# A change to a kernel

A Trainium2 kernel in Tile for eight cores. Each change is traced through the code before it is run; then its result is given, and at the end why.

## The inputs

From the reference program:

~~~python
kernel_name = 'mk_flamingo_gated_d1_seqx_r4_3d3011'
~~~

The reference program's inputs, by name, type and shape, before any split over the cores:

~~~text
x: bfloat16 [4, 512, 512]
ctx_1024: bfloat16 [4, 512, 256]
g_xattn: bfloat16 [1]
g_ffn: bfloat16 [1]
L0_xattn_in_proj_w: bfloat16 [512, 256]
L0_xattn_conv_w: bfloat16 [512, 4]
L0_xattn_conv_b: bfloat16 [512]
L0_xattn_x_proj_w: bfloat16 [48, 512]
L0_xattn_dt_proj_w: bfloat16 [512, 16]
L0_xattn_dt_proj_b: bfloat16 [512]
L0_xattn_A_log: bfloat16 [512, 16]
L0_xattn_D: bfloat16 [512]
L0_ffn_Wr: bfloat16 [32, 512]
L0_ffn_U: bfloat16 [32, 512, 16]
L0_ffn_V: bfloat16 [32, 16, 512]
L0_ffn_attr: bfloat16 [32, 32]
L0_ffn_Wa: bfloat16 [1, 32]
~~~

## The kernel

This version passes the check below.

~~~python
import functools
from types import SimpleNamespace
from concourse import bass, mybir
from concourse.libnrt import (
    TRN2_NUM_CORES_PER_NODE,
    PhysicalAddress,
    get_dma_mask_from_physical,
    logical_to_physical_core_id,
)
from concourse.masks import make_identity
from concourse.kernels.custom_comms.operand import DstId, remote_transfer
F32 = mybir.dt.float32
BF = mybir.dt.bfloat16
ALU = mybir.AluOpType
AF = mybir.ActivationFunctionType
NODE = TRN2_NUM_CORES_PER_NODE
L = 512
NCH = 3
OFF = (0, 256, 384)
WID = (256, 128, 128)
TBS = (128, 64, 64)
N = 16
NH = 4
def input_shard_spec():
    b = ("core_a", "core_b")
    return {
        "x": (b, None, None),
        "ctx_1024": (b, None, None),
        "L0_xattn_dt_proj_w": ("hbm", None),
        "L0_xattn_dt_proj_b": ("hbm",),
        "L0_xattn_A_log": ("hbm", None),
        "L0_xattn_D": ("hbm",),
    }
def _engines(mask, k):
    out, m = 0, 0
    for e in range(16):
        if mask >> e & 1 and m < k:
            out |= 1 << e
            m += 1
    assert m == k, (mask, k)
    return out
@functools.cache
def _plan(node_id_4):
    phys_of = [logical_to_physical_core_id(lg, node_id_4, trn_type="TRN2") for lg in range(NODE)]
    progs = {}
    for lg, ps in enumerate(phys_of):
        base = lg - lg % 8
        rank = lg % 8
        me, mate, root = ps, phys_of[base + (rank ^ 1)], phys_of[base]
        m_mate = get_dma_mask_from_physical(ps, mate)
        e_mate = _engines(m_mate, 8)
        e_self = _engines(get_dma_mask_from_physical(ps, ps) & ~e_mate, 8)
        e_root = _engines(get_dma_mask_from_physical(ps, root), 8)
        progs[ps] = (rank, (me, e_self), (mate, e_mate), (root, e_root))
    return tuple(progs[ph] for ph in range(NODE))
def kernel(tc, ins, outs):
    engines = {mybir.EngineType.PE, mybir.EngineType.Activation, mybir.EngineType.DVE,
               mybir.EngineType.Pool, mybir.EngineType.SP}
    with (
        tc.sbuf_pool(name="const", bufs=1) as cp,
        tc.sbuf_pool(name="work", bufs=6) as wp,
        tc.sbuf_pool(name="small", bufs=2) as sp,
        tc.psum_pool(name="psA", bufs=2) as psA,
        tc.psum_pool(name="psB", bufs=3) as psB,
        tc.psum_pool(name="psY", bufs=1) as psY,
        tc.manual_schedule(engines=engines),
    ):
        _emit(tc, ins, outs[0], cp, wp, sp, psA, psB, psY)
def _emit(tc, ins, out, cp, wp, sp, psA, psB, psY):
    nc = tc.nc
    V, S, G, T, SY = nc.vector, nc.scalar, nc.gpsimd, nc.tensor, nc.sync
    x, ctx = ins["x"], ins["ctx_1024"]
    P = "L0_xattn_"
    n_arms = NODE if _plan(0) == _plan(1) else 4 * NODE
    U32 = mybir.dt.uint32
    def cst(shape, dt, name):
        return cp.tile(shape, dt, name=name)
    def pa(shape, dt=F32):
        return psA.tile(shape, dt, name="pa")
    def pbt(shape, dt=F32):
        return psB.tile(shape, dt, name="pb")
    ctx_s = cst([128, 4, 256], BF, "ctx_s")
    w_s = cst([128, 4, 256], BF, "w_s")
    xp_s = cst([48, 512], BF, "xp_s")
    cw_s = cst([128, 4, 4], BF, "cw_s")
    cb_s = cst([128, 4], BF, "cb_s")
    dtw_s = cst([128, 2, 16], BF, "dtw_s")
    dtb_s = cst([128, 2], BF, "dtb_s")
    al_s = cst([128, 2, 16], BF, "al_s")
    D_s = cst([128, 2], BF, "D_s")
    gx_s = cst([128, 2], BF, "gx_s")
    xz_s = cst([128, 2, 512], BF, "xz_s")
    xr_s = cst([128, NCH, 512], BF, "xr_s")
    U_s = cst([128, 4, 512], BF, "U_s")
    V_s = cst([128, 4, 512], BF, "V_s")
    wr_s = cst([32, 512], BF, "wr_s")
    at_s = cst([32, 32], BF, "at_s")
    wa_s = cst([32, 1], BF, "wa_s")
    scr = nc.dram_tensor("c_rows", [N, L], BF)
    scrB = nc.dram_tensor("b_diag", [128, 4 * 64 * N], BF)
    S.dma_start(out=w_s[:], in_=ins[P + "in_proj_w"][:, :].rearrange("(t p) d -> p t d", p=128))
    SY.dma_start(out=ctx_s[:], in_=ctx[0].rearrange("(t p) d -> p t d", p=128))
    S.dma_start(out=cw_s[:], in_=ins[P + "conv_w"][:, :].rearrange("(t p) k -> p t k", p=128))
    SY.dma_start(out=xp_s[:], in_=ins[P + "x_proj_w"][:, :])
    SY.dma_start(out=dtw_s[:], in_=ins[P + "dt_proj_w"][:, :].rearrange("(t p) k -> p t k", p=128))
    SY.dma_start(out=cb_s[:], in_=ins[P + "conv_b"][:].rearrange("(t p) -> p t", p=128))
    SY.dma_start(out=dtb_s[:], in_=ins[P + "dt_proj_b"][:].rearrange("(t p) -> p t", p=128))
    SY.dma_start(out=al_s[:], in_=ins[P + "A_log"][:, :].rearrange("(t p) k -> p t k", p=128))
    SY.dma_start(out=D_s[:], in_=ins[P + "D"][:].rearrange("(t p) -> p t", p=128))
    warm = cst([128, 512], BF, "warm")
    V.memset(warm[:].bitcast(U32), 0)
    hs = SY.partition_id() % 2
    for t in range(2):
        SY.dma_start(out=xz_s[:, t, :], in_=x[0, bass.ds(hs * 256 + t * 128, 128), :])
    SY.dma_start(out=scrB[:, :].rearrange("p (a f) -> p a f", a=8), in_=warm[:].unsqueeze(1).broadcast_to([128, 8, 512]))
    SY.dma_start(out=wr_s[:], in_=ins["L0_ffn_Wr"][:, :])
    SY.dma_start(out=at_s[:], in_=ins["L0_ffn_attr"][:, :])
    SY.dma_start(out=wa_s[:], in_=ins["L0_ffn_Wa"][:, :].rearrange("o a -> a o"))
    for c in range(NCH):
        SY.dma_start(out=xr_s[:TBS[c], c, :], in_=x[0, bass.ds(hs * TBS[c] + OFF[c], TBS[c]), :])
    Uv = ins["L0_ffn_U"][:, :, :].rearrange("s (t p) r -> p t s r", p=128)
    def load_u(t):
        SY.dma_start(out=U_s[:, t, :].rearrange("p (s r) -> p s r", r=16), in_=Uv[:, t])
    for t in range(4):
        load_u(t)
    ident = cst([128, 128], BF, "ident")
    make_identity(nc, ident[:])
    G.dma_start(out=gx_s[:, 0:1], in_=ins["g_xattn"][:].unsqueeze(0).broadcast_to([128, 1]))
    G.dma_start(out=gx_s[:, 1:2], in_=ins["g_ffn"][:].unsqueeze(0).broadcast_to([128, 1]))
    S.preload_act_table_set("silu_and_others")
    pw = pbt([128, 512])
    for i in range(7):
        T.matmul(pw[:], warm[:, 0:128], warm[:], start=True, stop=True)
    idS = cst([128, 64], BF, "idS")
    G.tensor_tensor(idS[:], ident[:, 0:64], ident[:, 64:128], ALU.add)
    idN = cst([128, 64, NH], BF, "idN")
    G.tensor_copy(idN[:], idS[:].unsqueeze(2).broadcast_to([128, 64, NH]))
    mhalf = cst([128, 2], F32, "mhalf")
    V.memset(mhalf[:], -0.5)
    mone = cst([128, 1], F32, "mone")
    V.memset(mone[:], -1.0)
    eps = cst([128, 1], F32, "eps")
    V.memset(eps[:], 1e-5)
    ncmean = cst([128, 128], BF, "ncmean")
    V.memset(ncmean[:], -1.0 / 512)
    xin = cst([128, 4, 3 + L], BF, "xin")
    V.memset(xin[:, :, 0:3], 0.0)
    Wrc = cst([128, 4, 33], BF, "Wrc")
    V.memset(Wrc[:, :, 32:33], -1.0 / 512)
    big = cst([128, 2], F32, "big")
    V.memset(big[:], 1.0e30)
    hv = V.partition_id() % 2
    hg = G.partition_id() % 2
    Gt0 = cst([128, 8, 512], BF, "Gt0")
    Gt1 = cst([128, 4, 512], BF, "Gt1")
    Gt2 = cst([128, 4, 512], BF, "Gt2")
    Gt = [Gt0[:], Gt1[:], Gt2[:]]
    ctxT = cst([128, 2, 512], BF, "ctxT")
    wT = cst([128, 2, 512], BF, "wT")
    xpT = cst([128, 4, 48], BF, "xpT")
    dtT = cst([16, 2, 128], BF, "dtT")
    W2T = cst([128, 4, 256], BF, "W2T")
    cwf = cst([128, 4, 4], F32, "cwf")
    cbf = cst([128, 4], F32, "cbf")
    cdg = cst([128, 4, 4, 128], BF, "cdg")
    dtbf = cst([128, 2], F32, "dtbf")
    Df = cst([128, 2], F32, "Df")
    tg = cst([128, 2], F32, "tg")
    u = cst([128, 4, L], BF, "u")
    uo = cst([128, 2, L], BF, "uo")
    sz = cst([128, 2, L], BF, "sz")
    xd = cst([N, L], BF, "xd")
    BT = cst([128, 4, N], BF, "BT")
    dgB = cst([128, 4, 2, 64, 8], BF, "dgB")
    dgH = cst([128, 4, 64, NH], BF, "dgH")
    dgG = cst([128, 2, 64, NH], BF, "dgG")
    nA = cst([128, 2, N], F32, "nA")
    delta = cst([128, 2, L], F32, "delta")
    duP = cst([128, 2, 4, 256], BF, "duP")
    G.memset(duP[:].rearrange("p a b c -> p (a b c)").bitcast(U32), 0)
    duT = cst([128, 2, 2, 4, 128], BF, "duT")
    Cb = cst([128, N, L], BF, "Cb")
    mn = cst([128, 2, L], F32, "mn")
    Ddg = cst([128, 2, 128], BF, "Ddg")
    def tr_w(eh):
        q = pa([128, 2, 256], BF)
        for t in range(2):
            for d in range(2):
                T.transpose(q[:, d, t * 128:(t + 1) * 128], w_s[:, 2 * eh + t, d * 128:(d + 1) * 128], ident[:])
        V.tensor_copy(wT[:, :, eh * 256:(eh + 1) * 256], q[:])
    for d in range(2):
        q = pbt([128, 512], BF)
        for t in range(4):
            T.transpose(q[:, t * 128:(t + 1) * 128], ctx_s[:, t, d * 128:(d + 1) * 128], ident[:])
        S.copy(ctxT[:, d, :], q[:])
    tr_w(0)
    G.tensor_copy(cwf[:, 1:4], cw_s[:, 1:4])
    V.tensor_copy(cwf[:, 0:1], cw_s[:, 0:1])
    def mk_cdg(e):
        eng = V if e < 1 else G
        for k in range(4):
            eng.tensor_scalar(cdg[:, e, k, :], ident[:], cwf[:, e, k:k + 1], 1.0, ALU.mult, ALU.mult)
    def in_proj(e):
        q = pbt([128, 512])
        for d in range(2):
            T.matmul(q[:], wT[:, d, e * 128:(e + 1) * 128], ctxT[:, d, :], start=d == 0, stop=d == 1)
        if e == 0:
            S.copy(xin[:, e, 3:], q[:])
        else:
            V.tensor_copy(xin[:, e, 3:], q[:])
    def conv(e):
        q = pbt([128, 512])
        for k in range(4):
            T.matmul(q[:], cdg[:, e, k, :], xin[:, e, k:k + L], start=k == 0, stop=k == 3)
        S.activation(u[:, e, :], q[:], AF.Silu, bias=cbf[:, e:e + 1])
    mk_cdg(0)
    in_proj(0)
    tr_w(1)
    G.tensor_copy(cbf[:], cb_s[:])
    in_proj(1)
    mk_cdg(1)
    mk_cdg(2)
    mk_cdg(3)
    G.tensor_copy(dtbf[:], dtb_s[:])
    G.tensor_copy(Df[:], D_s[:])
    q = pa([128, 4, 48], BF)
    for e in range(4):
        T.transpose(q[:, e, :], xp_s[:, e * 128:(e + 1) * 128], ident[0:48, 0:48])
    S.copy(xpT[:], q[:])
    q = pa([16, 2, 128], BF)
    for e in range(2):
        T.transpose(q[:, e, :], dtw_s[:, e, :], ident[:])
    S.copy(dtT[:], q[:])
    st6 = cst([128, 2, 6], F32, "st6")
    mvz = cst([128, 2, 2], F32, "mvz")
    rz = cst([128, 2], F32, "rz")
    nmz = cst([128, 2], F32, "nmz")
    mrz = cst([128, 2], F32, "mrz")
    sg = cst([128, 2, L], BF, "sg")
    def z_stats(t):
        V.bn_stats(st6[:, t, :], xz_s[:, t, :])
        V.bn_aggr(mvz[:, t, :], st6[:, t, :])
    def z_rstd():
        V.tensor_scalar(rz[:], mvz[:, :, 1], 1e-5, None, ALU.add)
        G.tensor_tensor(rz[:], rz[:], mhalf[:], ALU.pow)
        G.tensor_tensor(mrz[:], mvz[:, :, 0], rz[:], ALU.mult)
        G.tensor_scalar(nmz[:], mrz[:], -1.0, 1.0, ALU.mult, ALU.mult)
    def z_silu(t):
        S.activation(sg[:, t, :], xz_s[:, t, :], AF.Silu, scale=rz[:, t:t + 1], bias=nmz[:, t:t + 1])
    def z_scale(t):
        G.tensor_scalar(sz[:, t, :], sg[:, t, :], tg[:, 0:1], 1.0, ALU.mult, ALU.mult)
    z_stats(0)
    z_stats(1)
    z_rstd()
    in_proj(2)
    conv(0)
    in_proj(3)
    for k in range(2):
        q = pa([128, 2, 256])
        for j in range(2):
            T.matmul(q[:, j, :], xp_s[0:16, (2 * k + j) * 128:(2 * k + j + 1) * 128],
                     dtT[:].rearrange("p a b -> p (a b)"), start=True, stop=True)
        V.tensor_copy(W2T[:, 2 * k:2 * k + 2], q[:])
    S.activation(tg[:], gx_s[:], AF.Tanh)
    z_silu(0)
    conv(1)
    for e in range(2):
        G.tensor_scalar(Ddg[:, e, :], ident[:], Df[:, e:e + 1], 1.0, ALU.mult, ALU.mult)
    conv(2)
    z_silu(1)
    conv(3)
    S.preload_act_table_set("natural_log_exp_and_others")
    pd = {}
    H = [slice(0, 256), slice(256, 512)]
    def dt_mm(e):
        pd[e] = pa([128, L])
        for k in range(3):
            T.matmul(pd[e][:], W2T[:, k, e * 128:(e + 1) * 128], u[:, k, :], start=k == 0, stop=False, skip_group_check=True)
    def dt_mm_last(e):
        for c in range(2):
            T.matmul(pd[e][:, H[c]], W2T[:, 3, e * 128:(e + 1) * 128], u[:, 3, H[c]], start=False, stop=True, skip_group_check=True)
    def sp_min(e, sl, eng=V):
        eng.tensor_scalar(mn[:, e, sl], pd[e][:, sl], dtbf[:, e:e + 1], 60.0, ALU.add, ALU.min)
    def sp_act(e, sl):
        S.activation(mn[:, e, sl], mn[:, e, sl], AF.Exp)
        S.activation(mn[:, e, sl], mn[:, e, sl], AF.Ln, bias=1.0)
    sixty = cst([128, 1], F32, "sixty")
    G.memset(sixty[:], 60.0)
    s_b = cst([128, 2], F32, "s_b")
    G.tensor_scalar(s_b[:], dtbf[:], -1.0, 60.0, ALU.mult, ALU.add)
    def sp_relu(e, sl):
        S.activation(mn[:, e, sl], pd[e][:, sl], AF.Relu, scale=-1.0, bias=s_b[:, e:e + 1])
    def sp_act2(e, sl):
        S.activation(mn[:, e, sl], mn[:, e, sl], AF.Exp, scale=-1.0, bias=sixty[:])
        S.activation(mn[:, e, sl], mn[:, e, sl], AF.Ln, bias=1.0)
    def sp_max(e, sl):
        V.scalar_tensor_tensor(delta[:, e, sl], pd[e][:, sl], dtbf[:, e:e + 1], mn[:, e, sl], ALU.add, ALU.max)
    def mk_du(e, c, eng, hr):
        blk = slice(0, 4) if c is None else slice(2 * c, 2 * c + 2)
        sl = slice(0, L) if c is None else H[c]
        eng.tensor_tensor(
            duP[:, e, blk].rearrange("p i (q k) -> p i q k", k=64)[:, :, 0:4:3, :],
            delta[:, e, sl].rearrange("p (i h k) -> p i h k", h=2, k=64),
            u[:, bass.ds(hr * 2 + e, 1), sl].rearrange("p o (i h k) -> p (o i) h k", h=2, k=64), ALU.mult)
    qT = {}
    def tr_duT(e, c, al=pbt):
        qT[(e, c)] = q = al([128, 2, 2, 128], BF)
        for i in range(2):
            for h in range(2):
                T.transpose(q[:, h, i, :], duP[:, e, 2 * c + i, h * 128:(h + 1) * 128], ident[:])
    def cp_duT(e, c, eng):
        eng(duT[:, e, :, 2 * c:2 * c + 2], qT.pop((e, c))[:])
    def mk_dgH(c):
        for lb in range(2 * c, 2 * c + 2):
            V.tensor_tensor(dgH[:, lb], idN[:], BT[:, lb, 0:NH].unsqueeze(1).broadcast_to([128, 64, NH]), ALU.mult)
    def mk_dgG():
        for lb in range(2):
            G.tensor_tensor(dgG[:, lb], idN[:], BT[:, lb, NH:2 * NH].unsqueeze(1).broadcast_to([128, 64, NH]), ALU.mult)
    def diag(lb, n0, n1):
        if n1 <= NH:
            return dgH[:, lb, :, n0:n1]
        if n1 <= 2 * NH and lb < 2:
            return dgG[:, lb, :, n0 - NH:n1 - NH]
        return dgB[:, lb, n0 // 8, :, n0 % 8:n0 % 8 + n1 - n0]
    dt_mm(0)
    dt_mm_last(0)
    q = pbt([128, 4, N])
    for lb in range(4):
        for e in range(4):
            T.matmul(q[:, lb, :], u[:, e, lb * 128:(lb + 1) * 128], xpT[:, e, 16:32], start=e == 0, stop=e == 3)
    px16 = pbt([N, L])
    for e in range(4):
        T.matmul(px16[:], xpT[:, e, 32:48], u[:, e, :], start=e == 0, stop=e == 3)
    dt_mm(1)
    dt_mm_last(1)
    sp_min(0, H[0])
    sp_act(0, H[0])
    sp_min(0, H[1])
    V.tensor_copy(BT[:], q[:])
    for hf in range(2):
        SY.dma_start(
            out=bass.AP(tensor=scrB, offset=hf * 64 * 4 * 64 * N, ap=[[4 * 64 * N + 8, 64], [512, 8], [1, 8]]),
            in_=BT[hf * 64:(hf + 1) * 64].rearrange("p b (h n) -> p (b h) n", h=2))
    mk_dgH(0)
    S.activation(nA[:], al_s[:], AF.Exp)
    G.tensor_scalar(nA[:], nA[:], -1.0, 1.0, ALU.mult, ALU.mult)
    S.copy(xd[:], px16[:])
    sp_act(0, H[1])
    SY.dma_start(out=scr[:, :], in_=xd[:])
    def ld_diag(lb0, lb1, h):
        SY.dma_start(
            out=dgB[:, lb0:lb1, h].rearrange("p b l n -> p b (l n)"),
            in_=scrB[:, :].rearrange("p (b h f) -> p b h f", b=4, h=2)[:, lb0:lb1, h])
    def ld_c(n0, n1, sl):
        SY.dma_start(out=Cb[:, n0:n1, sl], in_=scr[n0:n1, sl].unsqueeze(0).broadcast_to([128, n1 - n0, sl.stop - sl.start]))
    ld_c(0, 4, H[0])
    ld_diag(0, 2, 1)
    ld_diag(2, 3, 1)
    ld_c(4, 8, H[0])
    ld_c(8, 12, slice(0, 384))
    ld_c(12, N, slice(0, 384))
    ld_diag(3, 4, 1)
    ld_diag(2, 4, 0)
    ld_c(0, 8, H[1])
    ld_c(8, N, slice(384, L))
    sp_max(0, H[0])
    mk_du(0, 0, V, hv)
    mk_dgH(1)
    G.tensor_copy(uo[:], u[:, bass.ds(hg * 2, 2), :])
    mk_dgG()
    for t in range(2):
        z_scale(t)
    SY.dma_start(out=V_s[:], in_=ins["L0_ffn_V"][:, :, :].rearrange("s r h -> (s r) h").rearrange("(t p) h -> p t h", p=128))
    units = [(0, n, 2, 0, 256) for n in range(0, 8, 2)]
    units += [(0, n, 1, 0, 384) for n in range(8, N)]
    units += [(1, n, 2, 0, 256) for n in range(0, N, 2)]
    units += [(0, n, 4, 256, 384) for n in range(0, 8, 4)]
    units += [(1, n, 4, 256, 384) for n in range(0, N, 4)]
    units += [(e, n, 4, 384, 512) for e in range(2) for n in range(0, N, 4)]
    NU = len(units)
    pbs, dAs, hcs = {}, {}, {}
    a0 = cst([128, 2, 2, N], F32, "a0")
    a0h = cst([128, 2, 2, N], BF, "a0h")
    hA = [cst([128, 8 + 8 * e, 256], BF, f"hA{e}") for e in range(2)]
    hD = cst([128, 8, 384], BF, "hD")
    dC = cst([128, 8, 128], F32, "dC")
    fresh = set()
    hC = [[cdg[:].rearrange("p a b c -> p (a b) c"), xin[:].rearrange("p a b -> p (a b)")[:, 0:N * 128].rearrange("p (a b) -> p a b", a=N)],
          [cst([128, N, 128], BF, f"hC1{k}")[:] for k in range(2)]]
    dH = [cst([128, 2, 8, 128], F32, "dH0"), cst([128, 2, N, 128], F32, "dH1")]
    def hid(e, n0, n1, lo):
        if lo > 256 or (lo and (e or n0 < 8)):
            return hC[e][OFF.index(lo) - 1][:, n0:n1, :]
        if e == 0 and n0 >= 8:
            return hD[:, n0 - 8:n1 - 8, :]
        return hA[e][:, n0:n1, :]
    dn = cst([128, 2, 2, N], F32, "dn")
    def carry_dn(e):
        V.tensor_tensor(dn[:, e], nA[:, e, :].unsqueeze(1).broadcast_to([128, 2, N]),
                        delta[:, e, OFF[1]:L:128].unsqueeze(2).broadcast_to([128, 2, N]), ALU.mult)
    def carry_a(e):
        S.activation(a0[:, e], dn[:, e], AF.Exp)
    def carry(e, k, n0, n1):
        lo = 0 if k == 0 or (e == 0 and n0 >= 8) else OFF[1]
        V.tensor_tensor(a0h[:, e, k, n0:n1], a0[:, e, k, n0:n1], hid(e, n0, n1, lo)[:, :, OFF[k + 1] - 1 - lo], ALU.mult)
    def cut_at(e, *cols):
        st = cols[1] - cols[0] if len(cols) > 1 else 1
        S.copy(delta[:, e, cols[0]:cols[-1] + 1:st], big[:, 0:len(cols)])
        fresh.update((e, col) for col in cols)
    def b_mm(i):
        e, n, cnt, lo, hi = units[i]
        w = hi - lo
        pbs[i] = q = pbt([128, 512])
        qv = q[:, 0:cnt * w].rearrange("p (j l) -> p j l", j=cnt)
        for lb in range(lo // 128, hi // 128):
            for h in range(2):
                o = lb * 128 - lo + h * 64
                if cnt == 1:
                    T.matmul(q[:, o:o + 64], duT[:, e, h, lb, :], diag(lb, n, n + 1).rearrange("p l n -> p (l n)"), start=True, stop=True)
                else:
                    T.matmul(qv[:, :, o:o + 64], duT[:, e, h, lb, :], diag(lb, n, n + cnt).rearrange("p l n -> p n l"),
                             start=True, stop=lo == 0, skip_group_check=True)
        if lo:
            T.matmul(qv[:, :, 0], ident[:], a0h[:, e, OFF.index(lo) - 1, n:n + cnt], start=False, stop=True, skip_group_check=True)
    def exps(i):
        e, n, cnt, lo, hi = units[i]
        if lo:
            return
        if cnt == 1:
            dAs[i] = d = wp.tile([128, 512], F32, name="dA", bufs=5)
            S.activation(d[:, 0:hi], delta[:, e, 0:hi], AF.Exp, scale=nA[:, e, n:n + 1])
        else:
            dAs[i] = d = wp.tile([128, 512], F32, name="dA", bufs=5)
            assert e == 0 or (1, 0) in fresh
            for j in range(2):
                S.activation(d[:, H[j]], delta[:, e, H[0]], AF.Exp, scale=nA[:, e, n + j:n + j + 1])
    def exps_hi(e, n):
        assert (e, 384) in fresh and (e == 0 or (e, 256) in fresh)
        S.activation(dH[e][:, :, n, :], delta[:, e, H[1]].rearrange("p (c l) -> p c l", c=2), AF.Exp, scale=nA[:, e, n:n + 1])
    def exps_c2(n):
        assert (0, 384) in fresh
        S.activation(dC[:, n - 8, :], delta[:, 0, OFF[2]:L], AF.Exp, scale=nA[:, 0, n:n + 1])
    def zero0(n):
        V.memset(dH[0][:, 0, n:n + 4, 0], 0.0)
        if n:
            fresh.add((0, 256))
    def scan(i):
        e, n, cnt, lo, hi = units[i]
        q = pbs.pop(i)
        w = hi - lo
        h = hid(e, n, n + cnt, lo).rearrange("p j l -> p (j l)")
        if lo == 0:
            d = dAs.pop(i)[:, 0:cnt * w]
        elif e == 0 and n >= 8:
            d = dC[:, n - 8:n - 4, :].rearrange("p j l -> p (j l)")
        else:
            assert (e, lo) in fresh or i == 20
            d = dH[e][:, OFF.index(lo) - 1, n:n + 4, :].rearrange("p j l -> p (j l)")
        for sl in H if e == 0 and cnt == 2 else [slice(0, cnt * w)]:
            V.tensor_tensor_scan(h[:, sl], d[:, sl], q[:, sl], 0.0, ALU.mult, ALU.add)
    def hcm(i):
        e, n, cnt, lo, hi = units[i]
        w = hi - lo
        hcs[i] = t = wp.tile([128, 512], BF, name="hc", bufs=6)
        G = nc.vector if i in (19, 25, NU - 1) else nc.gpsimd
        G.tensor_tensor(t[:, 0:cnt * w].rearrange("p (j l) -> p j l", j=cnt), hid(e, n, n + cnt, lo), Cb[:, n:n + cnt, lo:hi], ALU.mult)
    pys = {}
    left = {}
    def parts(i):
        e, n, cnt, lo, hi = units[i]
        return [(e, k) for k in range(NCH) if lo <= OFF[k] < hi]
    for i in range(NU):
        for ek in parts(i):
            left[ek] = left.get(ek, 0) + units[i][2]
    done_py = []
    def y_begin(e, c):
        if e == 0:
            t = psY.tile([128, L], F32, name="py0")
            T.matmul(t[:], Ddg[:, e, :], uo[:, e, :], start=True, stop=False, skip_group_check=True)
            for k in range(NCH):
                pys[(0, k)] = t[:, OFF[k]:OFF[k] + WID[k]]
            pys["all"] = t
        else:
            w = WID[c]
            t = psY.tile([128, w], F32, name="py1")
            T.matmul(t[:], Ddg[:, e, :], uo[:, e, OFF[c]:OFF[c] + w], start=True, stop=False, skip_group_check=True)
            pys[(e, c)] = t[:]
    def y_mm(i):
        e, n, cnt, lo, hi = units[i]
        w = hi - lo
        t = hcs.pop(i)
        ek = parts(i)
        for k in ek:
            if k not in pys:
                y_begin(*k)
            left[k] -= cnt
            if left[k] == 0:
                done_py.append(k)
        dst = pys["all"][:, lo:hi] if len(ek) > 1 else pys[ek[0]]
        for j in range(cnt):
            T.matmul(dst, ident[:], t[:, j * w:(j + 1) * w], start=False, stop=left[ek[0]] == 0 and j == cnt - 1, skip_group_check=True)
    y2 = [cst([128, 2, 2, TBS[c]], BF, f"y2_{c}") for c in range(NCH)]
    yr = [cst([128, 4, TBS[c]], BF, f"yr_{c}") for c in range(NCH)]
    o_s = cst([128, NCH, 512], BF, "o_s")
    yc = mn[:, 0, :]
    def y_cp(c):
        assert left[(0, c)] == 0
        S.copy(yc[:, OFF[c]:OFF[c] + WID[c]], pys[(0, c)])
    def y_end0(c):
        sl = slice(OFF[c], OFF[c] + WID[c])
        G.tensor_tensor(
            y2[c][:, :, 0, :], yc[:, sl].rearrange("p (b l) -> p b l", b=2),
            sz[:, 0, sl].rearrange("p (b l) -> p b l", b=2), ALU.mult)
    def y_end(e, c):
        assert left[(e, c)] == 0
        sl = slice(OFF[c], OFF[c] + WID[c])
        V.tensor_tensor(
            y2[c][:, :, e, :], pys[(e, c)].rearrange("p (b l) -> p b l", b=2),
            sz[:, e, sl].rearrange("p (b l) -> p b l", b=2), ALU.mult)
    WrT = cst([128, 4, 32], BF, "WrT")
    UM = cst([128, 512], BF, "UM")
    Uc = cst([128, 4, 512], BF, "Uc")
    awb = cst([128, 32], F32, "awb")
    xrT = cst([128, NCH, 4, 128], BF, "xrT")
    def set_wr():
        q = pa([128, 4, 32], BF)
        for t in range(4):
            T.transpose(q[:, t, :], wr_s[:, t * 128:(t + 1) * 128], ident[0:32, 0:32])
        S.copy(WrT[:], q[:])
    def set_wrc():
        q = pa([128, 4, 32])
        for t in range(4):
            T.matmul(q[:, t, :], ident[:], WrT[:, t, :], start=True, stop=False)
            for k in range(4):
                T.matmul(q[:, t, :], ncmean[:], WrT[:, k, :], start=False, stop=k == 3)
        S.copy(Wrc[:, :, 0:32], q[:])
    um = {}
    def set_um(k):
        if k == 0:
            um["q"] = pa([128, 512])
        for t in range(2 * k, 2 * k + 2):
            T.matmul(um["q"][:], ncmean[:], U_s[:, t, :], start=t == 0, stop=t == 3)
        if k:
            S.copy(UM[:], um["q"][:])
    def set_uc(t):
        V.tensor_tensor(Uc[:, t, :], U_s[:, t, :], UM[:], ALU.add)
    atT = cst([32, 32], BF, "atT")
    def set_at():
        q = pa([32, 32], BF)
        T.transpose(q[:], at_s[:], ident[0:32, 0:32])
        S.copy(atT[:], q[:])
    def set_aw():
        q = pa([128, 32])
        T.matmul(q[:], wa_s[:].broadcast_to([32, 128]), atT[:], start=True, stop=True)
        S.activation(awb[:], q[:], AF.Exp, scale=-1.0)
        S.activation(awb[:], awb[:], AF.Ln, bias=1.0)
        S.activation(awb[:], awb[:], AF.Exp, scale=-1.0)
        G.tensor_scalar(awb[:], awb[:], 0.2, 1.0, ALU.mult, ALU.mult)
    def set_xrT(c):
        tp = TBS[c]
        q = pa([128, 4, 128], BF)
        for t in range(4):
            T.transpose(q[:, t, 0:tp], xr_s[:tp, c, t * 128:(t + 1) * 128], ident[:tp, :tp])
        S.copy(xrT[:, c, :, 0:tp], q[:, :, 0:tp])
    def ffn(c):
        st = {}
        last = c == NCH - 1
        al = pbt if last else pa
        tp = TBS[c]
        def s0a():
            st["ps"] = ps = al([128, 33])[:tp]
            for t in range(4):
                T.matmul(ps, xrT[:, c, t, 0:tp], Wrc[:, t, :], start=t == 0, stop=False, skip_group_check=True)
        def s0b():
            st["px"] = px = psY.tile([128, 512], F32, name="px")[:tp]
            T.matmul(px, ident[:tp, :tp], xr_s[:tp, c, :], start=True, stop=False, skip_group_check=True)
        def s0c():
            if last:
                st["ph"] = psY.tile([128, 512], F32, name="py0")[:tp]
            else:
                st["ph"] = pa([128, 512])[:tp]
            for t in range(4):
                T.matmul(st["ph"], xrT[:, c, t, 0:tp], Uc[:, t, :], start=t == 0, stop=False, skip_group_check=True)
        def s1():
            ps, ph = st["ps"], st["ph"]
            def add_h():
                for t in range(4):
                    T.matmul(ph, yr[c][:, t, :], Uc[:, t, :], start=False, stop=t == 3, skip_group_check=True)
            for t in range(4):
                T.matmul(ps, yr[c][:, t, :], Wrc[:, t, :], start=False, stop=t == 3, skip_group_check=True)
            if c == 1:
                add_h()
                s0b()
            px = st["px"]
            for t in range(4):
                T.matmul(px[:, t * 128:(t + 1) * 128], yr[c][:, t, :], ident[:], start=False, stop=t == 3, skip_group_check=True)
            if c != 1:
                add_h()
        def tile(shape, dt, name, **kw):
            return sp.tile([128] + shape, dt, name=name, **kw)[:tp]
        def s2():
            nm = tile([1], F32, "nm")
            st["m8"] = m8 = tile([8], F32, "m8")
            if last:
                S.copy(nm, st["ps"][:, 32:33])
                V.max(m8, st["ps"][:, 0:32])
            else:
                V.max(m8, st["ps"][:, 0:32])
                S.copy(nm, st["ps"][:, 32:33])
            sd = tile([32], F32, "sd")
            V.tensor_scalar(sd, st["ps"][:, 0:32], m8[:, 0:1], None, ALU.subtract)
            sq = tile([512], BF, "sq", bufs=1)
            ssq = tile([1], F32, "ssq")
            S.activation(sq, st["px"], AF.Square, bias=nm, accum_out=ssq)
            st["r"] = r = tile([1], F32, "r")
            lv = tile([1], F32, "lv")
            S.activation(lv, ssq, AF.Ln, scale=1.0 / 512, bias=eps[:tp])
            S.activation(r, lv, AF.Exp, scale=-0.5)
            st["ex"] = ex = tile([32], F32, "ex")
            st["Z"] = Z = tile([1], F32, "Z")
            S.activation(ex, sd, AF.Exp, scale=r, accum_out=Z)
            st["rt"] = rt = tile([1], F32, "rt")
            S.activation(rt, r, AF.Copy, scale=tg[:tp, 1:2])
            if c:
                st["x1"] = x1 = tile([512], F32, "x1")
                S.copy(x1, st["px"])
        def s2b():
            st["phs"] = phs = tile([512], BF, "phs", bufs=1)
            S.copy(phs, st["ph"])
        def s3():
            em = tile([32], F32, "em")
            sm = tile([1], F32, "sm")
            V.scalar_tensor_tensor(em, st["ps"][:, 0:32], st["m8"][:, 1:2], st["ex"], ALU.is_ge, ALU.mult, accum_out=sm)
            st["sm"], st["em"] = sm, em
            if c:
                mk_w(em)
                s3b()
            else:
                s3b()
                k1()
                k2()
                k4()
                k5()
                emk = tile([32], F32, "emk")
                V.tensor_scalar(emk, em, st["k"], None, ALU.mult)
                mk_w(emk)
        def s3b():
            jk = tile([32], F32, "jk")
            st["ga"] = ga = tile([1], F32, "ga")
            V.scalar_tensor_tensor(jk, st["em"], 1.0, awb[:tp], ALU.mult, ALU.mult, accum_out=ga)
        def mk_w(em):
            st["w"] = w = tile([512], BF, "w")
            for k in range(2 if last else 1):
                ws = H[k] if last else slice(0, 512)
                ns = (ws.stop - ws.start) // 16
                (V if c else G).tensor_tensor(
                    w[:, ws].rearrange("p (s r) -> p s r", r=16),
                    (st["ph"] if c else st["phs"])[:, ws].rearrange("p (s r) -> p s r", r=16),
                    em[:, ws.start // 16:ws.start // 16 + ns].unsqueeze(2).broadcast_to([tp, ns, 16]), ALU.mult)
        def s4():
            if last:
                st["wv"], st["pv"] = [], [(pbt([128, 256])[:tp], H[j]) for j in range(2)]
                for k in range(2):
                    q = pa([128, 2, 128], BF)[:, :, 0:tp]
                    for m in range(2):
                        T.transpose(q[:, m, :], st["w"][:, (2 * k + m) * 128:(2 * k + m + 1) * 128], ident[:tp, :tp])
                    wv = sp.tile([128, 2, 128], BF, name="wv")[:, :, 0:tp]
                    S.copy(wv, q)
                    st["wv"].append(wv)
                return
            q = pa([128, 4, 128], BF)[:, :, 0:tp]
            for m in range(4):
                T.transpose(q[:, m, :], st["w"][:, m * 128:(m + 1) * 128], ident[:tp, :tp])
            st["wv"] = wv = sp.tile([128, 4, 128], BF, name="wv")[:, :, 0:tp]
            S.copy(wv, q)
        def k1():
            st["den"] = den = tile([1], F32, "den")
            V.tensor_scalar(den, st["Z"], 1e-8, st["sm"], ALU.mult, ALU.add)
        def k2():
            st["rd"] = rd = tile([1], F32, "rd")
            V.reciprocal(rd, st["den"])
        def k4():
            st["t2"] = t2 = tile([1], F32, "t2")
            V.tensor_scalar(t2, st["ga"], st["rd"], 0.9, ALU.mult, ALU.add)
        def k5():
            st["k"] = k = tile([1], F32, "k")
            V.tensor_scalar(k, st["t2"], st["rd"], st["rt"], ALU.mult, ALU.mult)
        def s4b():
            wv = st["wv"]
            if last:
                for k in range(2):
                    for pv, sl in st["pv"]:
                        for m in range(2):
                            T.matmul(pv, wv[k][:, m, :], V_s[:, 2 * k + m, sl], start=k == m == 0, stop=k == m == 1, skip_group_check=True)
            elif c:
                pv = pa([128, 512])[:tp]
                for m in range(4):
                    T.matmul(pv, wv[:, m, :], V_s[:, m, :], start=m == 0, stop=m == 3)
                st["pv"] = [(pv, slice(0, 512))]
            else:
                for m in range(4):
                    T.matmul(st["px"], wv[:, m, :], V_s[:, m, :], start=False, stop=m == 3, skip_group_check=True)
        def s5():
            if c == 0:
                S.copy(o_s[:tp, c, :], st["px"])
                return
            for pv, sl in st["pv"]:
                V.scalar_tensor_tensor(o_s[:tp, c, sl], pv, st["k"], st["x1"][:, sl], ALU.mult, ALU.add)
        return SimpleNamespace(**{f.__name__: f for f in (s0a, s0b, s0c, s1, s2, s2b, s3, s4, k1, k2, k4, k5, s4b, s5)})
    with tc.collective(replica_groups=[list(range(8))], shared_outs=[t[:] for t in yr + [Gt0, Gt1, Gt2]], sems=2 * NCH + 1) as cc:
        def send(c):
            for arm in tc.SwitchCoreId([mybir.EngineType.Pool], n=n_arms):
                rank, me, mate, root = _plan(arm.node_id_4 & 1)[arm.pa.phys]
                h = rank % 2
                ts = []
                for (dst, eng), blk in ((me, h), (mate, 1 - h)):
                    pad = PhysicalAddress.from_phys(dst)
                    ts.append(remote_transfer(
                        dst_ids=[DstId(rid=pad.rid, pnc=pad.pnc)], dma_engine_mask=eng,
                        remote_sem=cc.sems[c].sem,
                        src=y2[c][:, blk, :, :], dst=yr[c][:, 2 * h:2 * h + 2, :]))
                cc.remote_dma_fused(ts)
        def recv(c):
            cc.wait_inc(cc.sems[c], 16, acquire=[yr[c][:]])
        def gather(c, parts):
            tp = TBS[c]
            for arm in tc.SwitchCoreId([mybir.EngineType.Pool, mybir.EngineType.SP], n=n_arms):
                rank, me, mate, root = _plan(arm.node_id_4 & 1)[arm.pa.phys]
                pad = PhysicalAddress.from_phys(root[0])
                for sl, sem in parts:
                    cc.remote_dma_fused([remote_transfer(
                        dst_ids=[DstId(rid=pad.rid, pnc=pad.pnc)], dma_engine_mask=root[1],
                        remote_sem=cc.sems[sem].sem,
                        src=o_s[:tp, c, sl], dst=Gt[c][:, rank, sl] if tp == 128 else Gt[c][(rank % 2) * 64:(rank % 2) * 64 + 64, rank // 2, sl])])
                if rank == 0:
                    for sl, sem in parts:
                        cc.wait_inc(cc.sems[sem], 64, acquire=[Gt[c][:, :, sl]])
                        for h in range(2 if tp == 128 else 1):
                            SY.dma_start(
                                out=out[:, OFF[c] + h * 128:OFF[c] + (h + 1) * 128, sl].rearrange("b p f -> p b f"),
                                in_=Gt[c][:, h::2, sl] if tp == 128 else Gt[c][:, :, sl])
        f0, f1, f2 = ffn(0), ffn(1), ffn(2)
        side = {}
        def at(i, fn, *a):
            side.setdefault(i, []).append((fn, a))
        FL = slice(0, 512)
        at(1, sp_relu, 1, FL)
        at(1, sp_act2, 1, FL)
        at(5, sp_max, 1, FL)
        at(5, carry_dn, 1)
        at(3, carry_a, 0)
        at(3, cut_at, 0, 384)
        at(6, mk_du, 1, None, V, hv)
        at(7, tr_duT, 1, 0, pa)
        at(8, cp_duT, 1, 0, S.copy)
        at(8, carry_a, 1)
        at(8, cut_at, 1, 0)
        at(8, cut_at, 1, 256, 384)
        at(9, tr_duT, 1, 1, pa)
        at(10, cp_duT, 1, 1, S.copy)
        for n in range(8):
            at(10 + n, exps_hi, 0, n)
            at(24 + n // 2, exps_c2, 8 + n)
        for n in range(N):
            at(min(17 + n // 2, 23), exps_hi, 1, n)
        at(5, set_wr)
        at(5, set_at)
        at(8, set_wrc)
        at(8, set_aw)
        for c in range(NCH):
            at(11 + 2 * c, set_xrT, c)
        at(12, set_um, 0)
        at(12, set_um, 1)
        for t in range(4):
            at(16 + t // 2, set_uc, t)
        at(20, zero0, 0)
        at(21, zero0, 4)
        at(14, carry, 0, 0, 0, 8)
        at(20, carry, 1, 0, 0, 16)
        at(23, carry, 0, 1, 0, 8)
        at(23, carry, 0, 1, 8, 16)
        at(26, carry, 1, 1, 0, 16)
        at(17, f0.s0a)
        at(18, f0.s0b)
        at(19, f0.s0c)
        at(22, y_end, 1, 0)
        at(22, send, 0)
        at(24, recv, 0)
        at(24, f0.s1)
        at(24, f0.s2)
        at(24, f0.s2b)
        at(25, f0.s3)
        at(27, f0.s4)
        at(28, f0.s4b)
        at(28, f0.s5)
        at(27, y_end, 1, 1)
        at(27, send, 1)
        at(29, gather, 0, [(FL, 3)])
        at(27, f1.s0a)
        at(28, f1.s0c)
        at(29, recv, 1)
        at(29, f1.s1)
        at(31, f1.s2)
        at(32, f1.s3)
        at(33, f1.k1)
        at(33, f1.k2)
        at(33, f2.s0c)
        tr_duT(0, 0)
        cp_duT(0, 0, V.tensor_copy)
        sp_max(0, H[1])
        b_mm(0)
        exps(0)
        carry_dn(0)
        scan(0)
        hcm(0)
        mk_du(0, 1, V, hv)
        b_mm(1)
        exps(1)
        exps(2)
        tr_duT(0, 1)
        cp_duT(0, 1, S.copy)
        b_mm(2)
        exps(3)
        done = 0
        for i in range(1, NU):
            for k in done_py:
                if k[0] == 0:
                    y_cp(k[1])
                    at(i + 1, y_end0, k[1])
            done_py.clear()
            if i + 3 < NU:
                exps(i + 3)
            for fn, a in side.get(i, ()):
                fn(*a)
            if i + 2 < NU:
                b_mm(i + 2)
            scan(i)
            hcm(i)
            lag = 4 if i < 12 else 3 if i < 18 else 1 if i in (20, 26) else 2
            while done <= i - lag:
                y_mm(done)
                done += 1
        f2.s0a()
        f2.s0b()
        y_mm(NU - 2)
        f1.s4()
        y_mm(NU - 1)
        y_end(1, 2)
        send(2)
        f1.k4()
        f1.k5()
        f1.s4b()
        f1.s5()
        recv(2)
        gather(1, [(slice(0, 512), 4)])
        f2.s1()
        f2.s2()
        f2.s3()
        f2.k1()
        f2.k2()
        f2.s4()
        f2.k4()
        f2.k5()
        f2.s4b()
        f2.s5()
        gather(2, [(H[0], 5), (H[1], 6)])
~~~

## The check

Each version is built for the chip and then run in the instruction-level simulator with its race detector on. The run must end, and the outputs must be finite and agree with the reference within bounds. A version can fail by a data race, a semaphore race, a deadlock, NaN or inf, wrong values, a read of memory that it has not written, or a refusal by the build. The simulator fills memory that was never written with NaN and refuses most reads of bytes that still belong to an earlier tile. Tile gives a tile its slot at its first write; tiles of one tag take their slots in the order in which the code first writes them, while other ready work may be reordered; a deadlock over slots is found when the kernel is built.

## Change 1, to the kernel above

~~~diff
--- before.py
+++ after.py
@@ -601,14 +601,13 @@
         def s2():
             nm = tile([1], F32, "nm")
             st["m8"] = m8 = tile([8], F32, "m8")
+            sd = tile([32], F32, "sd")
             if last:
                 S.copy(nm, st["ps"][:, 32:33])
-                V.max(m8, st["ps"][:, 0:32])
-            else:
-                V.max(m8, st["ps"][:, 0:32])
+            V.max(m8, st["ps"][:, 0:32])
+            V.tensor_scalar(sd, st["ps"][:, 0:32], m8[:, 0:1], None, ALU.subtract)
+            if not last:
                 S.copy(nm, st["ps"][:, 32:33])
-            sd = tile([32], F32, "sd")
-            V.tensor_scalar(sd, st["ps"][:, 0:32], m8[:, 0:1], None, ALU.subtract)
             sq = tile([512], BF, "sq", bufs=1)
             ssq = tile([1], F32, "ssq")
             S.activation(sq, st["px"], AF.Square, bias=nm, accum_out=ssq)
@@ -636,13 +635,13 @@
                 mk_w(em)
                 s3b()
             else:
+                k1()
                 s3b()
-                k1()
                 k2()
                 k4()
                 k5()
                 emk = tile([32], F32, "emk")
-                V.tensor_scalar(emk, em, st["k"], None, ALU.mult)
+                V.tensor_scalar(emk, em, st["num"], st["rr"], ALU.mult, ALU.mult)
                 mk_w(emk)
         def s3b():
             jk = tile([32], F32, "jk")
@@ -680,11 +679,14 @@
             st["rd"] = rd = tile([1], F32, "rd")
             V.reciprocal(rd, st["den"])
         def k4():
-            st["t2"] = t2 = tile([1], F32, "t2")
-            V.tensor_scalar(t2, st["ga"], st["rd"], 0.9, ALU.mult, ALU.add)
+            st["num"] = num = tile([1], F32, "num")
+            V.tensor_scalar(num, st["den"], 0.9, st["ga"], ALU.mult, ALU.add)
         def k5():
+            st["rr"] = rr = tile([1], F32, "rr")
+            V.tensor_scalar(rr, st["rd"], st["rd"], st["rt"], ALU.mult, ALU.mult)
+        def k6():
             st["k"] = k = tile([1], F32, "k")
-            V.tensor_scalar(k, st["t2"], st["rd"], st["rt"], ALU.mult, ALU.mult)
+            V.tensor_tensor(k, st["num"], st["rr"], ALU.mult)
         def s4b():
             wv = st["wv"]
             if last:
@@ -706,7 +708,7 @@
                 return
             for pv, sl in st["pv"]:
                 V.scalar_tensor_tensor(o_s[:tp, c, sl], pv, st["k"], st["x1"][:, sl], ALU.mult, ALU.add)
-        return SimpleNamespace(**{f.__name__: f for f in (s0a, s0b, s0c, s1, s2, s2b, s3, s4, k1, k2, k4, k5, s4b, s5)})
+        return SimpleNamespace(**{f.__name__: f for f in (s0a, s0b, s0c, s1, s2, s2b, s3, s4, k1, k2, k4, k5, k6, s4b, s5)})
     with tc.collective(replica_groups=[list(range(8))], shared_outs=[t[:] for t in yr + [Gt0, Gt1, Gt2]], sems=2 * NCH + 1) as cc:
         def send(c):
             for arm in tc.SwitchCoreId([mybir.EngineType.Pool], n=n_arms):
@@ -790,19 +792,19 @@
         at(24, f0.s2)
         at(24, f0.s2b)
         at(25, f0.s3)
-        at(27, f0.s4)
-        at(28, f0.s4b)
-        at(28, f0.s5)
+        at(26, f0.s4)
+        at(26, f1.s0c)
+        at(27, f0.s4b)
+        at(27, f0.s5)
         at(27, y_end, 1, 1)
         at(27, send, 1)
         at(29, gather, 0, [(FL, 3)])
-        at(27, f1.s0a)
-        at(28, f1.s0c)
+        at(28, f1.s0a)
         at(29, recv, 1)
         at(29, f1.s1)
-        at(31, f1.s2)
-        at(32, f1.s3)
-        at(33, f1.k1)
+        at(30, f1.s2)
+        at(31, f1.s3)
+        at(32, f1.k1)
         at(33, f1.k2)
         at(33, f2.s0c)
         tr_duT(0, 0)
@@ -821,6 +823,7 @@
         cp_duT(0, 1, S.copy)
         b_mm(2)
         exps(3)
+        early = (carry, carry_a, zero0, cut_at, cp_duT, exps_hi, exps_c2)
         done = 0
         for i in range(1, NU):
             for k in done_py:
@@ -831,9 +834,13 @@
             if i + 3 < NU:
                 exps(i + 3)
             for fn, a in side.get(i, ()):
-                fn(*a)
+                if fn in early:
+                    fn(*a)
             if i + 2 < NU:
                 b_mm(i + 2)
+            for fn, a in side.get(i, ()):
+                if fn not in early:
+                    fn(*a)
             scan(i)
             hcm(i)
             lag = 4 if i < 12 else 3 if i < 18 else 1 if i in (20, 26) else 2
@@ -849,6 +856,7 @@
         send(2)
         f1.k4()
         f1.k5()
+        f1.k6()
         f1.s4b()
         f1.s5()
         recv(2)
@@ -861,6 +869,7 @@
         f2.s4()
         f2.k4()
         f2.k5()
+        f2.k6()
         f2.s4b()
         f2.s5()
         gather(2, [(H[0], 5), (H[1], 6)])
~~~

### Trace

1. The hunks in order.
   - s2: the `sd` subtraction goes ahead of the `nm` copy when not last; tags `sd`, `m8`, `nm`.
   - s3: `k1()` goes before `s3b()`; `emk` takes `st["num"]` and `st["rr"]`.
   - k4/k5/k6: tag `t2` goes, `num` and `rr` come; `k` moves to k6.
   - The namespace gains `k6`.
   - The schedule: f0.s4 27→26, f0.s4b and f0.s5 28→27, f1.s0c 28→26, f1.s0a 27→28, f1.s2 31→30, f1.s3 32→31, f1.k1 33→32; PSUM tags `pa` and `px`.
   - The loop: side functions in `early` run before `b_mm(i + 2)`, the rest after it.
   - The tail: `f1.k6()` and `f2.k6()` are added.

2. s2. Does `sd` read `m8` before it exists? `V.max(m8, ...)` is still emitted first, on the same engine, and Tile tracks that read-after-write. The Trainium skill's VectorE page warns that the pipeline flush does not make such a read safe, so a semaphore is needed; Tile generates it from tile accesses. `nm` is still written before `S.activation(sq, ..., bias=nm)`. In the last case the order is copy, max, subtract, as before. Both engines read `ps`'s bank, which Tile serializes.

3. Algebra. Formerly k = (ga·rd + 0.9)·rd·rt. Now num = 0.9·den + ga, rr = rd·rd·rt, and k = num·rr = (0.9·den + ga)·rd²·rt. With rd = 1/den this is 0.9·rd·rt + ga·rd²·rt, the same value. Range: `sm` sums `ex` over entries at or above the second maximum; the maximum itself has sd = 0 and adds 1, so den ≥ 1 and rd² stays finite. For c = 0, `emk` = em·num·rr, the same product. Values agree up to fp32 rounding.

4. Names. For c = 0, s3 runs em/sm, `k1` (Z from s2, sm just set), `s3b` (ga), `k2` (rd), `k4` (den, ga), `k5` (rd, rt from s2), then `emk`. Each is set before its read. `k` is absent for f0, but s5 with c == 0 returns after the `px` copy without reading it. For f1: s2 at 30, s3 at 31, k1 at 32, k2 at 33, then k4, k5, k6 before s5. For f2: k1, k2, s4, k4, k5, k6, s5. All names close.

5. Operands. `tensor_scalar(num, den, 0.9, ga)` has an immediate then a [P,1] pointer, the form of k1. `rr` and `emk` use two F32 pointers of one dtype, as the skill's VectorE page demands. k6 has two SBUF inputs, both starting at partition 0, so no quadrant differs.

6. Small-pool slots. Two buffers per tag: f2 takes f0's slot. `den` now lives until k4: f2.k1 takes f0's `den`, read last inside f0.s3. `num` and `rr` of f0 are last read by `emk`; f1's take the second slot; f2's take f0's. No first write waits on a later reader. Space: one net new tag, 2 × 32 B = 64 B per partition. Does that overflow? The large constants (`Cb` 16384, `dH1` 16384, the Gt trio 16384, `hA` 12288, and so on) with `dA` 10240, `hc` 6144 and about 10 KiB small come to roughly 203 KiB by rounded addition against about 208 KiB usable; 64 B does not bridge that gap.

7. Units. 0–3 and 4–11 are e=0 first parts, 12–19 e=1 first, 20–21 and 22–25 the second parts, 26–29 and 30–33 the third; NU = 34. Does any b_mm lose its producer? b_mm(12) is at i=10: `cp_duT(1,1)` at 10 is early, so it precedes; its transpose at 9 is non-early but one trip before. b_mm(22) is at i=20 and reads `a0h` from `carry(1,0,0,16)` at 20: early, and scans 12–19 are emitted by i=19. b_mm(20) at 18 has its carry at 14. b_mm(26) at 24 has carries at 23, after scan(21). b_mm(30) at 28 has its carry at 26, after scan(25). All close.

8. Does early order break same-trip pairs? At 8, `carry_a(1)` reads `dn` from `carry_dn` at 5, and the cuts follow `mk_du` at 6, so the uncut delta was already used. exps(12) at i=9 finds (1,0) fresh. At 5 `sp_max`, `carry_dn`, `set_wr` and `set_at` are all non-early and keep their order, so `pd[1]` is read before `set_at` needs its slot. `zero0(0)` at 20 still precedes scan(20).

9. `pa` with two slots. At 17 ps0, at 19 ph0; ph0 is released by s2b at 24, ps0 by em at 25. At 26: f0.s4's q takes one slot, ph1 (s0c) the other. At 28: ps1 takes q's slot after `S.copy(wv, q)`, emitted at 26. f1.s1 at 29 accumulates on ps1 and ph1. s3 at 31 reads both; f1.s4's q comes after the loop. Could ph1 opening before ps1 leave a third tile outstanding? The live pair never exceeds two, with every releasing read emitted before the next first write. Accumulation flags stay in separate banks.

10. `px`, one slot. f0.s4b then f0.s5 at 27 read it out; f1.s1 calls s0b at 29; f1.s2 copies x1 at 30; f2.s0b comes after the loop. `py1`: y_mm(19) is emitted at the end of i=21, y_end(1,0) at 22, y_mm(22) opens the next at 24; y_mm(25) by i=26 (lag 1), y_end(1,1) at 27. The asserts hold. `py0`: y_cp(2) at 32 precedes f2.s0c at 33. `pb`: b_mm(i+2) reuses the slot that scan(i−1) releases, and no side call in the loop uses `pbt`.

11. Transfers. send(0) 22, recv(0) 24, send(1) 27, then gather(0) 29 before recv(1) 29: same emission order, same counts of 16 and 64. f0.s5 writes `o_s[:,0]` at 27, ahead of gather(0). No core sends after a wait that its mate's send depends on. `yr` is read by s1 after recv, still.

12. Weighing. No fault was met. The riskiest change is the carry for unit 22, made in the very trip that emits b_mm(22); `early = (carry, ...)` keeps it ahead. The next is the f1.s0c/s0a swap, closed by the two-slot count of step 9. The forecast is a pass, with a small reserve for the tight `pa` rotation and space.

Verdict before the run: it passes the check (chance of passing: 91 in 100).

### Result

The version passed the check.

## Why change 1 passed

A near version read memory that it had not written, or went out of bounds:

~~~text
concourse.bass_interp.WorkerFailure: Worker process crashed during simulation: 1 (exit code 1), 2 (exit code 1), 3 (exit code 1), 4 (exit code 1), 5 (exit code 1), 6 (exit code 1), 7 (exit code 1), 8 (exit code 1)
Worker 1 raised RuntimeError: Attempt to read data for sbuf tensor delta_218 (id: 57) accessed memory that's uninitialized
(The other workers' errors are in this exception's `raised`, and on stderr.)
~~~

From that version to this one:

~~~diff
--- before.py
+++ after.py
@@ -824,5 +824,5 @@
         b_mm(2)
         exps(3)
-        early = (carry, carry_a, carry_dn, zero0, cut_at, cp_duT, exps_hi, exps_c2)
+        early = (carry, carry_a, zero0, cut_at, cp_duT, exps_hi, exps_c2)
         done = 0
         for i in range(1, NU):
~~~

The easiest place to break is trip 5 of the loop, where `at(5, sp_max, 1, FL)` is registered before `at(5, carry_dn, 1)`. `sp_max(1, FL)` is the first writer of `delta[:, 1, :]`. `carry_dn(1)` reads `delta[:, e, OFF[1]:L:128]`, that is columns 256 and 384 of that half, into `dn`.

The changed loop runs side functions in `early` before `b_mm(i + 2)` and the others after it, each group in registration order. In this version `carry_dn` is not in `early`, so it stays in the second group behind `sp_max`. `carry_a(1)`, which reads `dn`, comes three trips later, at 8.

The near version listed `carry_dn` in `early` while `sp_max` stayed out. At trip 5 the read was then emitted before the first write; the only other writes to those columns, by `cut_at`, come at 8. A dependency tracked from emitted accesses cannot order a read behind a write not yet emitted, and the simulator stopped with "sbuf tensor delta_218 ... uninitialized". The message names the tensor but not the instruction; that the reader is `carry_dn(1)` follows from the single differing line.

The deciding rule comes from the code: a function may move to `early` only if its same-trip producers are in `early` ahead of it. The moved `carry`, `carry_a`, `zero0` and the rest meet it. Behaviour on a chip: not run.

The trace in hindsight. The forecast was right. Step 8 decided it: `sp_max` and `carry_dn` "are all non-early and keep their order".

Step 6 is false in "about 10 KiB small": x1 4096, w and wv 2048 each, sq and phs 1024 each, five 32-wide tags 1280, fourteen small tags 896 make 12,416 bytes. Its "roughly 203 KiB" is about 206 KiB when all tiles of the three SBUF pools are summed, a margin near 2 KiB. Its "Two buffers per tag" is false for `sq` and `phs`, which have `bufs=1`; `sq` is never read and only f0 writes `phs`, so its conclusion on slots stands.

Step 7 is false in giving `cp_duT(1,1)` as the producer for b_mm(12): units 12–19 cover columns 0 to 256, so it is `cp_duT(1,0)` at 8.

Step 10 is false in "y_mm(19) is emitted at the end of i=21": lag 1 at 20 puts it at i=20.

The result settles the space and slot doubts for the build.

To carry over. When a loop's callbacks are split into a group run before and a group run after some other call, check each callback moved to the first group against every callback of the same trip that it reads from. A producer left in the second group makes the read come first.
